# A change to a kernel

A Trainium2 kernel in raw Bass. Each change is traced through the code before it is run; then its result is given, and at the end why.

## The inputs

From the reference program:

~~~python
kernel_name = 'mk_seq_preln_d2_jaxref_r8_03c967'
~~~

The reference program's inputs, by name, type and shape:

~~~text
L0_attn_x: float32 [8, 512, 256]
L0_attn_W_dt: float32 [256, 256]
L0_attn_b_dt: float32 [256]
L0_attn_W_B: float32 [256, 256]
L0_attn_W_C: float32 [256, 256]
L0_attn_A_log: float32 [256]
L0_attn_D_skip: float32 [256]
L0_ffn_router_weight: float32 [64, 256]
L0_ffn_gate_up_proj: float32 [64, 256, 192]
L0_ffn_down_proj: float32 [64, 96, 256]
L1_attn_Wq: float32 [256, 2048]
L1_attn_bq: float32 [2048]
L1_attn_Wkd: float32 [256, 64]
L1_attn_bkd: float32 [64]
L1_attn_Wku: float32 [64, 1024]
L1_attn_bku: float32 [1024]
L1_attn_Wo: float32 [2048, 256]
L1_attn_bo: float32 [256]
L1_ffn_gate_W_packed: int32 [2048, 128]
L1_ffn_gate_scales: float32 [2048, 8]
L1_ffn_up_W_packed: int32 [2048, 128]
L1_ffn_up_scales: float32 [2048, 8]
L1_ffn_down_W_packed: int32 [256, 1024]
L1_ffn_down_scales: float32 [256, 64]
~~~

## The kernel

This version passes the check below. Parts that the changes do not touch are left out, as marked.

~~~python
from contextlib import ExitStack
import numpy as np
import concourse.bass as bass
from concourse import mybir
F32 = mybir.dt.float32
BF16 = mybir.dt.bfloat16
F16 = mybir.dt.float16
I32 = mybir.dt.int32
ALU = mybir.AluOpType
ACT = mybir.ActivationFunctionType
AX = mybir.AxisListType
ds = bass.ds
P = 128
NB, S, D = 8, 512, 256
T = NB * S
TT = S // P
DC = D // P
# ... lines 18 to 23 left out
NH, HD, NKV, LAT, SELD, SELK = 16, 128, 4, 64, 64, 64
# ... lines 25 to 43 left out
def stage1(nc, a, acc, xg, slots):
    xa = acc[0]
    with ExitStack() as st:
        sp = Space(nc, st, "s1_")
        sb, sem = sp.sb, sp.sem
        ident = sb("ident", [P, P])
# ... lines 50 to 103 left out
        before = sb("before", [P, NE], BF16)
# ... lines 105 to 153 left out
        o_done = sem("o_done")
# ... lines 155 to 208 left out
        def _(sy):
# ... lines 210 to 218 left out
            with sy.Fori(0, NB // 2) as i:
                for u in range(2):
                    sy.wait_ge(x_free, seq(i, u) + 1)
                    sy.dma_start(xb[:, u], one(x_v[ds(seq(i, u), 1)])).then_inc(x_in[u], 16)
            sy.wait_ge(blank_out, 16 * (NCH - 1))
        @block.gpsimd
        def _(po):
            po.sem_inc(x_free, 2)
            po.memset(blank[:], 0.0).then_inc(blank_done, 1)
            po.memset(ident[:], 0.0).then_inc(consts_pool, 1)
# ... lines 229 to 246 left out
            def front(n, u, m):
                po.wait_ge(veps_done, n)
                po.tensor_tensor(rstd[:], veps[:], half_neg[:], ALU.pow).then_inc(rstd_done, 1)
                po.wait_ge(xn_done, n)
                po.wait_ge(x_in[u], m * 16)
                po.tensor_tensor(xd[:, u], xn[:, u], dskip[:].unsqueeze(1).broadcast_to([P, TT, D]),
                                 ALU.mult).then_inc(dx_done, 1)
                po.wait_ge(dx_done, n)
                po.tensor_tensor(xd[:, u], xd[:, u], xb[:, u], ALU.add).then_inc(xd_done, 1)
                po.wait_ge(xd_done, n)
                po.sem_inc(x_free, 1)
                if not first(n):
                    po.wait_ge(h_done, (n - 1) * DC)
                for c in range(DC):
                    po.wait_ge(ub_done, (n - 1) * DC + c + 1)
                    po.tensor_tensor(ux[:, c], ub[:, c], xnt[:, c], ALU.mult).then_inc(ux_done, 1)
# ... lines 263 to 275 left out
        def _(ac):
# ... lines 277 to 281 left out
            def front(n, u, m):
                k = (n - 1) * DC
                if not first(n):
                    ac.wait_ge(ux_done, k)
                    ac.wait_ge(h_done, k)
                for c in range(DC):
                    ac.wait_ge(t_done, k + c + 1)
                    ac.copy(xnt[:, c], bank_t[c][:]).then_inc(xnt_done, 1)
                for c in range(DC):
                    ac.wait_ge(d_done, k + c + 1)
                    ac.activation(z[:, c], bank_d[c][:], ACT.Identity, bias=b_dt[:, c:c + 1]).then_inc(z_done, 1)
                for c in range(DC):
                    ac.wait_ge(z_done, k + c + 1)
                    ac.activation(az[:, c], z[:, c], ACT.Abs).then_inc(az_done, 1)
                for c in range(DC):
                    ac.wait_ge(az_done, k + c + 1)
                    ac.activation(ez[:, c], az[:, c], ACT.Exp, scale=-1.0).then_inc(ez_done, 1)
                for c in range(DC):
                    ac.wait_ge(ez_done, k + c + 1)
                    ac.activation(lz[:, c], ez[:, c], ACT.Ln, bias=1.0).then_inc(lz_done, 1)
                for c in range(DC):
                    ac.wait_ge(dt_done, k + c + 1)
                    ac.activation(abar[:, c], dt[:, c], ACT.Exp, scale=a_neg[:, c:c + 1]).then_inc(abar_done, 1)
            def back(n, u):
                for c in range(DC):
                    ac.wait_ge(t2_done, (n - 1) * DC + c + 1)
                    ac.copy(xn2t[:, c], bank_t[c][:]).then_inc(xn2t_done, 1)
# ... lines 309 to 312 left out
                ac.dma_start(one(xg_v[ds(n - 1, 1)]), rows[:]).then_inc(rows_out, 16)
                ac.dma_start(one(xa_v[ds(n - 1, 1)]), x1[:]).then_inc(xa_out, 16)
# ... lines 315 to 325 left out
        def _(pe):
            pe.wait_ge(consts_in, 16 * 7)
            pe.wait_ge(consts_pool, 13)
            def front(n, u, m):
                k = (n - 1) * DC
                pe.wait_ge(xn_done, n)
                for c in range(DC):
                    for t in range(TT):
                        mm = pe.transpose(bank_t[c][:, t * P:(t + 1) * P], xn[:, u, t, c * P:(c + 1) * P], ident[:])
                    mm.then_inc(t_done, 1)
                pe.wait_ge(xnt_done, k + DC)
                if not first(n):
                    pe.wait_ge(z_done, k)
                    pe.wait_ge(ub_done, k)
                    pe.wait_ge(acc_free, n - 1)
                for w, banks, done in ((w_dt, bank_d, d_done), (w_b, bank_b, b_done)):
                    for m in range(DC):
                        for c in range(DC):
                            mm = pe.matmul(banks[m][:], w[:, c, m * P:(m + 1) * P], xnt[:, c],
                                           start=(c == 0), stop=(c == DC - 1))
                        mm.then_inc(done, 1)
            def back(n, u):
# ... lines 348 to 350 left out
                for half in range(2):
# ... lines 352 to 356 left out
                    mm.then_inc(o_done, 1)
# ... lines 358 to 381 left out
                for half in range(2):
                    for gg in range(EG // 2):
                        g = half * (EG // 2) + gg
                        for t in range(TT):
                            mm = pe.matmul(bank_b[half][:, gg * 128:(gg + 1) * 128],
# ... lines 387 to 390 left out
            front(1, 0, 1)
            with pe.Fori(0, NB // 2 - 1) as i:
                for u in range(2):
                    front(seq(i, u) + 2, 1 - u, i + 1 + u)
                    back(seq(i, u) + 1, u)
            front(NB, 1, NB // 2)
# ... lines 397 to 399 left out
            for lo in range(LO):
                mm = pe.matmul(bank_t[0][:, 0:2 * NE], spread[:, lo],
                               slot_m[:, :, :, lo, :].rearrange("p g v e -> p v e g"),
                               start=(lo == 0), stop=(lo == LO - 1))
            mm.then_inc(fin_pe, 1)
        @block.vector
        def _(ve):
# ... lines 407 to 416 left out
            ve.tensor_reduce(same_e[:], ident[:].rearrange("p (h j) -> p j h", j=LO), AX.X, ALU.add).then_inc(same_done, 1)
            def alone(ve):
                ve.nop(nofuse=True)
            def norm(src, st_, mv_, ve_, rs_, dst, n, sems):
                s_stat, s_mv, s_ve, s_rs, s_out = sems
                for t in range(TT):
                    ve.bn_stats(st_[:, t], src(t)).then_inc(s_stat, 1)
                for t in range(TT):
                    ve.wait_ge(s_stat, (n - 1) * TT + t + 1)
                    alone(ve)
                    ve.bn_aggr(mv_[:, t], st_[:, t]).then_inc(s_mv, 1)
                ve.wait_ge(s_mv, n * TT)
                ve.tensor_scalar(ve_[:], mv_[:, :, 1], EPS, None, ALU.add).then_inc(s_ve, 1)
# ... lines 430 to 433 left out
            def front(n, u, m):
                k = (n - 1) * DC
                ve.wait_ge(x_in[u], m * 16)
                norm(lambda t: xb[:, u, t], stat, mv, veps, rstd, lambda t: xn[:, u, t], n,
                     (stat_done, mv_done, veps_done, rstd_done, xn_done))
                for c in range(DC):
                    ve.wait_ge(lz_done, k + c + 1)
                    ve.scalar_tensor_tensor(out=dt[:, c], in0=z[:, c], scalar=0.0, in1=lz[:, c],
                                            op0=ALU.max, op1=ALU.add).then_inc(dt_done, 1)
                for c in range(DC):
                    ve.wait_ge(dt_done, k + c + 1)
                    ve.wait_ge(b_done, k + c + 1)
                    ve.tensor_tensor(ub[:, c], bank_b[c][:], dt[:, c], ALU.mult).then_inc(ub_done, 1)
                for c in range(DC):
                    ve.wait_ge(ux_done, k + c + 1)
                    ve.wait_ge(abar_done, k + c + 1)
                    ve.tensor_tensor_scan(h[:, u, c], abar[:, c], ux[:, c], 0.0, ALU.mult, ALU.add).then_inc(h_done, 1)
            def back(n, u):
# ... lines 452 to 454 left out
                for half in range(2):
                    ve.wait_ge(o_done, (n - 1) * 2 + half + 1)
                    ve.wait_ge(xd_done, n)
                    t0 = half * 2
                    ve.tensor_tensor(x1[:, t0:t0 + 2].rearrange("p t d -> p (t d)"), bank_o[half][:],
                                     xd[:, u, t0:t0 + 2].rearrange("p t d -> p (t d)"), ALU.add).then_inc(x1_done, 1)
# ... lines 461 to 466 left out
                alone(ve)
                for t in range(TT):
                    ve.max(top8[:, t], lg[:, t]).then_inc(top_done, 1)
                for t in range(TT):
                    ve.wait_ge(top_done, (n - 1) * TT + t + 1)
                    alone(ve)
# ... lines 473 to 480 left out
                ve.tensor_reduce(esum[:], es[:], AX.X, ALU.add).then_inc(esum_done, 1)
# ... lines 482 to 487 left out
                ve.scalar_tensor_tensor(out=q0[:].rearrange("p t e -> p (t e)"), in0=sel[:].rearrange("p t e -> p (t e)"),
                                        scalar=-1024.0, in1=bank_o[1][:, 0:TT * NE], op0=ALU.mult, op1=ALU.add)\
                    .then_inc(q0_done, 1)
                ve.tensor_reduce(bsum[:], sel[:].rearrange("p t e -> p e t"), AX.X, ALU.add).then_inc(bsum_done, 1)
                ve.wait_ge(q0_done, n)
                ve.sem_inc(q_free, 1)
                ve.tensor_scalar(qi[:], q0[:], 1023.0, None, ALU.add).then_inc(qi_done, 1)
                ve.wait_ge(bsum_done, n)
                ve.tensor_tensor(before_f[:], before_f[:], bsum[:], ALU.add).then_inc(beforef_done, 1)
# ... lines 497 to 505 left out
                for t in range(TT):
# ... lines 507 to 513 left out
                    ve.tensor_scalar(oh_v[:, t, 1], oh_lo[:], tile_no[:, ds(m, 1)], None, ALU.mult).then_inc(v_done, 1)
                    ve.wait_ge(v_done, 2 * m + 2)
                for half in range(2):
                    ve.wait_ge(inv_done, (n - 1) * 2 + half + 1)
                    part = slot_acc[:, half * (EG // 2):(half + 1) * (EG // 2)].rearrange("p g v l e -> p (g v l e)")
                    ve.tensor_tensor(part, bank_b[half][:], part, ALU.add).then_inc(acc_done, 1)
                ve.wait_ge(acc_done, 2 * n)
                ve.sem_inc(acc_free, 1)
            front(1, 0, 1)
            with ve.Fori(0, NB // 2 - 1) as i:
                for u in range(2):
                    front(seq(i, u) + 2, 1 - u, i + 1 + u)
                    back(seq(i, u) + 1, u)
            front(NB, 1, NB // 2)
# ... lines 528 to 535 left out
            for lo in range(LO):
                ins = ve.tensor_copy(spread[:, lo, :, lo], same_hi[:])
# ... lines 538 to 541 left out
            ve.scalar_tensor_tensor(out=tid[:], in0=tokf[:, 1], scalar=float(P), in1=tokf[:, 0],
                                    op0=ALU.mult, op1=ALU.add).then_inc(fin, 1)
            ve.tensor_scalar(emp[:], tokf[:, 0], 0.5, float(2 * T), ALU.is_lt, ALU.mult).then_inc(fin, 1)
            ve.wait_ge(fin, 5)
            ve.tensor_scalar(gf[:], tid[:], -1.0, 0.0, ALU.add, ALU.max).then_inc(fin, 1)
            ve.scalar_tensor_tensor(out=sf[:], in0=tid[:], scalar=-1.0, in1=emp[:], op0=ALU.add, op1=ALU.add)\
# ... lines 548 to 554 left out
def stage2(nc, a, acc, xg, slots, wffn):
    R = 4
    PIECE = 3 * FN // NE
    with ExitStack() as st:
        sp = Space(nc, st, "s2_")
        sb, sem = sp.sb, sp.sem
        ident = sb("ident2", [P, P])
# ... lines 562 to 608 left out
        def known(e):
            return isinstance(e, int)
# ... lines 611 to 624 left out
        def _(sy):
            def load(e, j):
                sy.dma_start(w_gu[:, j], gu_v[ds(e, 1)].rearrange("o p c f -> (o p) c f")).then_inc(w_in[j], 16)
                sy.dma_start(w_dn[0:FF, j], dn_v[ds(e, 1)].rearrange("o f d -> (o f) d")).then_inc(w_in[j], 16)
# ... lines 629 to 638 left out
        def _(po):
            po.memset(ident[:], 0.0).then_inc(id0, 1)
            po.wait_ge(id0, 1)
            po.affine_select(out=ident[:], in_=ident[:], compare_op=ALU.not_equal, fill=1.0, base=0,
# ... lines 643 to 648 left out
            def scatter(e, j, i):
# ... lines 650 to 654 left out
                po.indirect_dma_start(acc[c], bass.IndirectOffsetOnAxis(ap=sidx[:, j], axis=0), ys[:, j], None,
                                      bounds_check=T - 1, oob_is_err=False, compute_op=ALU.add)\
# ... lines 657 to 667 left out
        def _(ac):
            def turned(e, j):
                ac.wait_ge(t_done, e + 1)
                ac.copy(xet[:, j % 2].rearrange("p c s -> p (c s)"), bank_t[j % 2][:, 0:DC * P]).then_inc(xet_done, 1)
# ... lines 672 to 674 left out
            def weigh(e, j):
                ac.wait_ge(y_done, e + 1)
                ac.activation(ys[:, j], bank_y[j % 2][:, 0:D], ACT.Copy, scale=xe[:, j, ds(e + D, 1)])\
                    .then_inc(ys_done, 1)
            def step(e, j, i):
                if not known(e) or e + 2 < NE:
                    turned(e + 2, j + 2)
# ... lines 682 to 685 left out
            turned(0, 0)
            turned(1, 1)
# ... lines 688 to 690 left out
        def _(pe):
            pe.wait_ge(id_done, 1)
            def turn(e, j, i):
                pe.wait_ge(xe_in[j % R], i * 16 + 16)
                for c in range(DC):
                    mm = pe.transpose(bank_t[j % 2][:, c * P:(c + 1) * P], xe[:, j % R, c * P:(c + 1) * P], ident[:])
                mm.then_inc(t_done, 1)
# ... lines 698 to 710 left out
            def step(e, j, i):
                if not known(e) or e + 2 < NE:
                    turn(e + 2, j + 2, i + (j + 2) // R)
# ... lines 714 to 716 left out
            turn(0, 0, 0)
            turn(1, 1, 0)
# ... lines 719 to 721 left out
        def _(ve):
            def gather_index(e, j):
                ve.tensor_copy(gidx[:, j], slots[:, ds(e, 1), 0]).then_inc(gidx_done, 1)
            def scatter_index(e, j):
                ve.tensor_copy(sidx[:, j], slots[:, ds(e, 1), 1]).then_inc(sidx_done, 1)
# ... lines 727 to 730 left out
            def dequantise(e):
                w = codes[:, ds(e * PIECE, PIECE)]
# ... lines 733 to 737 left out
                ve.tensor_scalar(va[:], mag[:], 2.0, -8.0, ALU.mult, ALU.add).then_inc(va_done, 1)
                ve.tensor_scalar(vd[:], sgn[:], -0.25, 1.0, ALU.mult, ALU.add).then_inc(vd_done, 1)
                ve.wait_ge(va_done, e + 1)
                ve.scalar_tensor_tensor(out=vb[:], in0=mag[:], scalar=-2.0, in1=va[:], op0=ALU.add, op1=ALU.max)\
# ... lines 742 to 749 left out
                ve.tensor_tensor(wffn[:, :, ds(e * PIECE, PIECE)], va[:],
                                 scales[:, ds(e * PIECE, PIECE)].unsqueeze(1).broadcast_to([P, 2, PIECE]),
# ... lines 752 to 768 left out
def stage3(nc, a, acc, wffn, out):
    H2 = HD // 2
    QS = float(HD) ** -0.5
    AUG = LAT + 1
    WIDE = S + (TT - 1) * P
    with ExitStack() as st:
        sp = Space(nc, st, "s3_")
        sb, sem = sp.sb, sp.sem
        ident = sb("ident3", [P, P])
# ... lines 778 to 780 left out
        wq = sb("wq", [P, DC, NH * HD])
        wqs = sb("wqs", [P, 4, DC, HD])
        wst = sb("wst", [P, 4, 2, 2, P])
        wqsel = sb("wqsel", [P, DC, SELD])
        wkd = sb("wkd", [P, DC, LAT])
        wkk = sb("wkk", [P, NKV, HD])
        wksel = sb("wksel", [P, SELD])
        bq = sb("bq", [P, NH])
        bk = sb("bk", [P, NKV])
        bkd = sb("bkd", [P, 1])
        bqsel = sb("bqsel", [P, 1])
        bksel = sb("bksel", [P, 1])
        rcos = sb("rcos", [P, S])
        rsin = sb("rsin", [P, S])
        wvo = sb("wvo", [P, NH // 2, D])
        obias = sb("obias", [P, D])
        bv_sb = sb("bv_sb", [P, NKV])
# ... lines 798 to 800 left out
        bnbuf4 = sb("bnbuf4", [P, TT, 6])
        mv3 = sb("mv3", [P, TT, 2])
        mv4 = sb("mv4", [P, TT, 2])
# ... lines 804 to 809 left out
        xo = sb("xo", [P, TT, D])
        x4 = sb("x4", [P, TT, D])
        xn4 = sb("xn4", [P, TT, D])
        xn3t = sb("xn3t", [P, DC, S])
        xn4t = sb("xn4t", [P, 2, S])
        kvdt = sb("kvdt", [P, S])
        kva = sb("kva", [P, TT, AUG])
        qsel = sb("qsel", [P, S])
        ksel = sb("ksel", [P, S])
        qst = sb("qst", [P, P])
        kr = sb("kr", [P, NKV, S])
        qa = sb("qa", [P, S])
        qb = sb("qb", [P, S])
# ... lines 823 to 831 left out
        ym = sb("ym", [P, TT, NH, LAT])
        gl, it = pr[:, 0:2], pr[:, 2:4]
        yt = qr[:].rearrange("p j n -> p (j n)").rearrange("p (s c q) -> p s c q", s=2, c=NH // 2)
        sr = sm
        eq, eo = pt[:, 0], pt[:, 1]
        ka, kb = qa, qb
        xs, ob = xin[0], xn4
        bvb = xn4[:, 0:2].rearrange("p t d -> p (t d)").rearrange("p (g q) -> p g q", g=NKV)
        bo_sb = x4[:, 0]
        wvt_sb = x4[:, 1].rearrange("p (g l) -> p g l", g=NKV)
        wo_sb = ym[:].rearrange("p t h l -> p (t h l)").rearrange("p (h d) -> p h d", h=NH)
        bq_ = sp.banks("bank3_q", 2)
        bs = sp.banks("bank3_s", 2)
        bp = sp.banks("bank3_p", 2)
        by = sp.banks("bank3_y", 2)
        names = """w3_in c0 c3 wvt_done wvo_done ob_ready obias_done xs_done xt_done stat3 agg3 ve3 rs3 xn3_done xo_done
            t3_done xn3t_done kvd_done kvdt_done kvt_done kva_done qk_done qksel_done k_done krope_a krope_done kr_done
            q_done qrope_a qrope_done qr_done s_done ttr_done exp_done tp_done pte_done pv_done rec_done norm_done
            yt_done yte_done o_done x4_done stat4 agg4 ve4 rs4 xn4_done t4_done xn4t_done
# ... lines 851 to 853 left out
        (w3_in, c0, c3, wvt_done, wvo_done, ob_ready, obias_done, xs_done, xt_done, stat3, agg3, ve3, rs3, xn3_done, xo_done,
         t3_done, xn3t_done, kvd_done, kvdt_done, kvt_done, kva_done, qk_done, qksel_done, k_done, krope_a,
         krope_done, kr_done, q_done, qrope_a, qrope_done, qr_done, s_done, ttr_done, exp_done, tp_done, pte_done,
         pv_done, rec_done, norm_done, yt_done, yte_done, o_done, x4_done, stat4, agg4, ve4, rs4, xn4_done,
# ... lines 858 to 867 left out
        def quads(eng, step):
            with eng.Fori(0, 3) as g:
                for j in range(4):
                    step(g, j)
            for j in range(4):
# ... lines 873 to 878 stand in the diff
            return [(o, TT - 1 - o) for o in range(TT)]
        block = nc.Block()
        block.__enter__()
        @block.sync
        def _(sy):
            for dst, src in ((wq[:], a["wq"].rearrange("(c p) n -> p c n", p=P)),
                             (wqsel[:], a["wqsel"].rearrange("(c p) n -> p c n", p=P)),
                             (wkd[:], a["L1_attn_Wkd"].rearrange("(c p) n -> p c n", p=P)),
                             (wkk[0:LAT], a["wkk"].rearrange("l (g n) -> l g n", g=NKV)),
                             (wksel[0:LAT], a["wksel"]),
                             (bq[:], a["bq"]), (bk[:], a["bk"]), (bkd[0:LAT], a["bkd"]),
                             (bqsel[0:SELD], a["bqsel"]), (bksel[0:SELD], a["bksel"]),
# ... lines 891 to 895 left out
            def load_x(b):
                if not isinstance(b, int):
                    sy.wait_ge(xo_done, b)
                    sy.wait_ge(xn3_done, b)
                for c in range(NCH):
                    sy.dma_start(xin[c][:], one(acc_v[c][ds(b, 1)])).then_inc(x_in[c], 16)
            def stage_q(g, j):
                sy.dma_start(wqs[:, j], wq[:, :, ds((g * 4 + j) * HD, HD)]).then_inc(wq_in[j], 16)
            def stage_ffn(g, j):
                for w in range(2):
                    sy.dma_start(wst[:, j, w], wffn[:, :, ds(w * FN + (g * 4 + j) * P, P)]).then_inc(wst_in[j], 16)
# ... lines 907 to 912 left out
            def sequence(b, more):
                if more:
# ... lines 915 to 919 left out
                if more:
# ... lines 921 to 927 left out
                if more:
# ... lines 929 to 932 left out
                sy.dma_start(one(out_v[ds(b, 1)]), ob[:]).then_inc(out_done, 16)
# ... lines 934 to 938 left out
        def _(po):
            po.memset(ident[:], 0.0).then_inc(c0, 1)
# ... lines 941 to 947 left out
            po.affine_select(out=ident[:], in_=ident[:], compare_op=ALU.not_equal, fill=1.0, base=0,
# ... lines 949 to 952 left out
                             base=(TT - 1) * P, pattern=[[-1, WIDE]], channel_multiplier=1).then_inc(c3, 1)
            po.sem_inc(qr_done, 1)
            po.sem_inc(kr_done, 1)
# ... lines 956 to 969 stand in the diff
                po.tensor_tensor(qr[:, j], qa[:], qb[:], ALU.add).then_inc(qr_done, 1)
            def attention(b):
                with po.Fori(0, 4) as g:
                    for j in range(4):
                        rotate(b, g, j)
            def second_norm(b):
                po.wait_ge(ve4, b + 1)
# ... lines 977 to 988 stand in the diff
        def _(ac):
            ac.sem_inc(exp_done, 2)
            ac.sem_inc(pte_done, 2)
            ac.sem_inc(yte_done, 2)
            ac.sem_inc(gelu_done, 2)
            ac.wait_ge(w3_in, 16 * N_W)
            for hp in range(NH // 2):
                ac.wait_ge(wvt_done, hp + 1)
                ac.copy(wvo[0:LAT, hp], bs[hp % 2][0:LAT, 0:D])
                ac.copy(wvo[LAT:P, hp], bs[hp % 2][0:LAT, D:2 * D]).then_inc(wvo_done, 1)
            def front(b):
# ... lines 1000 to 1011 stand in the diff
                ac.wait_ge(ms_done, b * 4 + i + 1)
                ac.wait_ge(qksel_done, b * 2 + 2)
                ac.copy(qst[0:SELD], qsel[0:SELD, ds(i * P, P)]).then_inc(qst_done, 1)
            def exponents(b, g, j, o):
# ... lines 1016 to 1018 left out
                ac.activation(pr[:, t, 0:n], sm[:, o % 2, 0:n], ACT.Exp, bias=nm[:, o % 2], scale=-1.0)\
                    .then_inc(exp_done, 1)
            def head(b, g, j):
                k = (b * 16 + g * 4 + j) * 4
                for o, t in tiles():
                    n = (t + 1) * P
                    ac.wait_ge(tp_done, k + o + 1)
                    ac.wait_ge(pv_done, k + o + 1)
                    ac.copy(pt[:, o % 2, 0:n], bp[o % 2][:, 0:n]).then_inc(pte_done, 1)
                    if o > 0 and following(g, j):
# ... lines 1029 to 1041 stand in the diff
                    ac.copy(xn4t[:, c], bp[c][:]).then_inc(xn4t_done, 1)
            def gelu(b, g, j):
                f = b * 16 + g * 4 + j
                ac.wait_ge(g_done, f + 1)
# ... lines 1046 to 1063 stand in the diff
                        select_query(b + 1, g)
                    gelu(b, g, j)
                quads(ac, chunk)
            with ac.Fori(0, NB - 1) as b:
# ... lines 1068 to 1070 left out
        def _(pe):
            pe.sem_inc(pv_done, 2)
            pe.sem_inc(o_done, 2)
# ... lines 1074 to 1077 left out
            for hp in range(NH // 2):
                if hp >= 2:
                    pe.wait_ge(wvo_done, hp - 1)
                for i in range(2):
                    h = hp * 2 + i
                    mm = pe.matmul(bs[hp % 2][0:LAT, i * D:(i + 1) * D], wvt_sb[:, h // G], wo_sb[:, h],
                                   start=(i == 0), stop=True, skip_group_check=True)
                mm.then_inc(wvt_done, 1)
            pe.wait_ge(ob_ready, NKV)
            for h in range(NH):
                mm = pe.matmul(bp[0][:, 0:D], bvb[:, h // G], wo_sb[:, h], start=(h == 0), stop=(h == NH - 1))
            mm.then_inc(ob_ready, 1)
            def front(b):
                pe.wait_ge(xn3_done, b + 1)
                for c in range(DC):
# ... lines 1093 to 1118 stand in the diff
                alone(pe)
                pe.matmul(bs[0][:], qst[0:SELD], ksel[0:SELD], start=True, stop=True).then_inc(ms_done, 1)
# ... lines 1121 to 1129 stand in the diff
                m = b * 16 + g * 4 + j
                n = (t + 1) * P
                if o == 0:
                    pe.wait_ge(qr_done, m + 1 + 1)
                pe.wait_ge(ttr_done, m * 4 + o + 1)
                pe.matmul(bs[o % 2][:, 0:n], qr[:, j, t * P:(t + 1) * P],
                          kr[:, ds(g, 1), 0:n].rearrange("p o n -> p (o n)"), start=True, stop=True)\
                    .then_inc(s_done, 1)
            def head(b, g, j):
                m = b * 16 + g * 4 + j
                k = m * 4
                def transpose(o, t):
                    pe.wait_ge(exp_done, k + o + 1 + 2)
                    pe.wait_ge(pte_done, k + o + 1)
                    for i in range(t + 1):
                        mm = pe.transpose(bp[o % 2][:, i * P:(i + 1) * P], pr[:, t, i * P:(i + 1) * P], ident[:])
                    mm.then_inc(tp_done, 1)
# ... lines 1147 to 1154 left out
                if not (isinstance(g, int) and g == 3 and j >= 2):
                    query(b, g + (j + 2) // 4, (j + 2) % 4)
                for o, t in tiles():
                    transpose(o, t)
                    if following(g, j):
                        scores(b, *following(g, j), o)
# ... lines 1161 to 1188 stand in the diff
                    for t in range(TT):
                        mm = pe.transpose(bp[c][:, t * P:(t + 1) * P], xn4[:, t, c::2], ident[:])
                    mm.then_inc(t4_done, 1)
                pe.wait_ge(xn4t_done, b * 2 + 2)
                for c in range(2):
                    pe.matmul(bp[c][:], zero_w[:], zero_m[:], start=True, stop=False, skip_group_check=True)
            def gate_up(b, g, j):
# ... lines 1196 to 1199 left out
                for w, banks, done in ((0, bq_, g_done), (1, by, u_done)):
# ... lines 1201 to 1203 left out
            def down(b, g, j):
                f = b * 16 + g * 4 + j
                pe.wait_ge(inter_done, f + 1 + 2)
                at = 2 * FN + (g * 2 + j // 2) * D
                for t in range(TT):
                    mm = pe.matmul(bp[t // 2][:, (t % 2) * D:(t % 2 + 1) * D], it[:, j % 2, t * P:(t + 1) * P],
                                   wffn[:, j % 2, ds(at, D)], start=False, stop=False, skip_group_check=True)
# ... lines 1211 to 1236 stand in the diff
                    pe.wait_ge(qksel_done, b * 2 + 4)
                    pe.wait_ge(kva_done, b + 2)
                gate_up(b, 0, 0)
                def chunk(g, j):
                    if j == 0 and more:
# ... lines 1242 to 1247 stand in the diff
                sequence(b, True)
            sequence(NB - 1, False)
        @block.vector
        def _(ve):
            ve.sem_inc(xs_done, 1)
            ve.sem_inc(x4_done, 2)
            ve.sem_inc(krope_done, 2)
            ve.sem_inc(qrope_done, 2)
# ... lines 1256 to 1263 left out
            for g in range(NKV):
                ve.tensor_copy(bvb[:, g], bv_sb[:, g:g + 1].broadcast_to([P, P])).then_inc(ob_ready, 1)
            ve.wait_ge(ob_ready, NKV + 1)
            ve.tensor_tensor(obias[:], bp[0][:, 0:D], bo_sb, ALU.add)\
                .then_inc(obias_done, 1)
            def sum_stats(b, t):
# ... lines 1270 to 1272 left out
                ins = ve.tensor_tensor(xs[:, t], xin[0][:, t], xin[1][:, t], ALU.add)
# ... lines 1274 to 1277 left out
                ve.bn_stats(bnbuf[:, t], xs[:, t]).then_inc(stat3, 1)
                ve.wait_ge(stat3, b * 4 + t + 1)
                alone(ve)
                ve.bn_aggr(mv3[:, t], bnbuf[:, t]).then_inc(agg3, 1)
            def first_norm(b):
                ve.wait_ge(agg3, b * 4 + 4)
                ve.tensor_scalar(veps3[:], mv3[:, :, 1], EPS, None, ALU.add).then_inc(ve3, 1)
# ... lines 1285 to 1288 left out
            def rotary(src, bias, ta, tb, done_a, done, n):
                ve.scalar_tensor_tensor(out=ta[:], in0=src[:], scalar=bias(0, P), in1=rcos[:], op0=ALU.add, op1=ALU.mult)\
                    .then_inc(done_a, 1)
                ve.scalar_tensor_tensor(out=tb[H2:P], in0=src[0:H2], scalar=bias(0, H2), in1=rsin[0:H2], op0=ALU.add,
# ... lines 1293 to 1300 stand in the diff
                    rotary(bq_[g % 2], lambda lo, hi: bk[lo:hi, g:g + 1], ka, kb, krope_a, krope_done, n)
            def query(b, g, j):
# ... lines 1303 to 1309 stand in the diff
                n = (t + 1) * P
                ve.wait_ge(s_done, k + o + 1)
                ve.wait_ge(exp_done, k + o + 1)
                alone(ve)
                ve.tensor_tensor_reduce(sm[:, o % 2, 0:n], bs[o % 2][:, 0:n], mask[:, t, 0:n], -QS, 3.0e38,
                                        ALU.add, ALU.min, nm[:, o % 2]).then_inc(ttr_done, 1)
            def head(b, g, j):
                m = b * 16 + g * 4 + j
                k = m * 4
                if not (isinstance(g, int) and g == 3 and j >= 2):
                    query(b, g + (j + 2) // 4, (j + 2) % 4)
# ... lines 1321 to 1323 left out
                ve.wait_ge(pv_done, k + 4 + 2)
                y = by[j % 2][:, 0:TT * AUG].rearrange("p (t l) -> p t l", l=AUG)
                ve.wait_ge(norm_done, m + 2)
                ve.reciprocal(rec[:], y[:, :, LAT]).then_inc(rec_done, 1)
# ... lines 1328 to 1345 stand in the diff
                ve.wait_ge(out_done, b * 16 + 16)
                for t in range(TT):
                    ins = ve.tensor_scalar(xn4[:, t], x4[:, t], mv4[:, t, 0:1], rstd4[:, t:t + 1], ALU.subtract, ALU.mult)
                ins.then_inc(xn4_done, 1)
            def select_start(b, i):
                ve.wait_ge(ms_done, b * 4 + i + 1 + 1)
                ve.tensor_tensor(s0[:], bs[0][:], causal[:, ds((TT - 1) * P - i * P, S)], ALU.add).then_inc(s0_done, 1)
            def select_round(b, i, r):
# ... lines 1354 to 1359 left out
                alone(ve)
                ve.max(m8[:], src).then_inc(mx_done, 1)
                ve.wait_ge(mx_done, n + 1)
                alone(ve)
                ve.match_replace(sr[:, r % 2], m8[:], src, GONE).then_inc(mr_done, 1)
            def select_end(b, i):
# ... lines 1366 to 1369 left out
                ve.tensor_tensor(eo, eq, offdiag[:, ds((TT - 1) * P - i * P, S)], ALU.mult).then_inc(eo_done, 1)
                ve.wait_ge(eo_done, n)
                ve.tensor_tensor(mask[:, ds(i, 1)].rearrange("p o n -> p (o n)"), eo,
                                 causal[:, ds((TT - 1) * P - i * P, S)], ALU.add).then_inc(mask_done, 1)
            def hidden(b, g, j):
                f = b * 16 + g * 4 + j
                ve.wait_ge(u_done, f + 1)
                ve.wait_ge(gelu_done, f + 1 + 2)
                ve.wait_ge(dn_done, f + 1)
                ve.tensor_tensor(it[:, j % 2], by[j % 2][:], gl[:, j % 2], ALU.mult).then_inc(inter_done, 1)
# ... lines 1380 to 1395 stand in the diff
                    head(b, g, j)
                    if more and isinstance(g, int):
                        sum_stats(b + 1, j)
# ... lines 1399 to 1411 stand in the diff
                        if j == 3:
                            select_end(b + 1, g)
                quads(ve, chunk)
                ve.wait_ge(dn_done, b * 16 + 16 + 2)
                ve.wait_ge(out_done, b * 16 + 16)
                for half in range(2):
                    t0 = half * 2
                    ve.tensor_tensor(ob[:, t0:t0 + 2].rearrange("p t d -> p (t d)"), bp[half][:],
                                     x4[:, t0:t0 + 2].rearrange("p t d -> p (t d)"), ALU.add).then_inc(fo_done, 1)
# ... lines 1421 to 1425 left out
def lay_out(inputs):
# ... lines 1427 to 1442 left out
    kd = NKV * HD
    a["wq"] = t["L1_attn_Wq"].reshape(D, NH, HD)[:, :, pair].reshape(D, NH * HD)
    a["wqsel"] = t["L1_attn_Wq"][:, :SELD]
    a["wkk"] = wku[:, :kd].reshape(LAT, NKV, HD)[:, :, pair].reshape(LAT, kd)
    a["wksel"] = wku[:, :SELD]
    a["wvt"] = wku[:, kd:].reshape(LAT, NKV, HD).transpose(2, 1, 0)
    a["bq"] = t["L1_attn_bq"].reshape(NH, HD)[:, pair].T
    a["bk"] = bku[:kd].reshape(NKV, HD)[:, pair].T
    a["bv"] = bku[kd:].reshape(NKV, HD).T
    a["bkd"] = t["L1_attn_bkd"][:, None]
    a["bqsel"] = t["L1_attn_bq"][:SELD, None]
    a["bksel"] = bku[:SELD, None]
# ... lines 1455 to 1485 left out
~~~

## The check

Each version is built for the chip and then run in the instruction-level simulator with its race detector on. The run must end, and the outputs must be finite and agree with the reference within bounds. A version can fail by a data race, a semaphore race, a deadlock, NaN or inf, wrong values, a read of memory that it has not written, or a refusal by the build. The simulator fills memory that was never written with NaN and refuses most reads of bytes that still belong to an earlier tile.

## Change 1, to the kernel above

~~~diff
--- before.py
+++ after.py
@@ -873,6 +873,10 @@
                 step(3, j)
         def alone(eng):
             eng.nop(nofuse=True)
+        def query_bank(g, j):
+            return bs[1] if isinstance(g, int) and g == 0 and j < 2 else bq_[j % 2]
+        def early(g, j):
+            return j // 2 if isinstance(g, int) and g == 3 and j % 2 == 0 else None
         def following(g, j):
             return None if isinstance(g, int) and g == 3 and j == 3 else (g + (j + 1) // 4, (j + 1) % 4)
         def tiles():
@@ -956,14 +960,14 @@
             def first_norm(b):
                 po.wait_ge(ve3, b + 1)
                 po.tensor_tensor(rstd3[:], veps3[:], half_neg[:], ALU.pow).then_inc(rs3, 1)
-            def front(b):
+            def keys(b, g):
+                po.wait_ge(krope_done, b * 4 + g + 1 + 2)
+                po.tensor_tensor(kr[:, g], ka[:], kb[:], ALU.add).then_inc(kr_done, 1)
+            def residual(b):
                 po.wait_ge(x4_done, b * 4 + 2)
                 po.wait_ge(xs_done, b + 2)
                 po.tensor_tensor(xo[:], xs[:], obias[:].unsqueeze(1).broadcast_to([P, TT, D]), ALU.add)\
                     .then_inc(xo_done, 1)
-                for g in range(NKV):
-                    po.wait_ge(krope_done, b * 4 + g + 1 + 2)
-                    po.tensor_tensor(kr[:, g], ka[:], kb[:], ALU.add).then_inc(kr_done, 1)
             def rotate(b, g, j):
                 c = g * 4 + j
                 po.wait_ge(qrope_done, b * 16 + c + 1 + 2)
@@ -977,12 +981,18 @@
                 po.tensor_tensor(rstd4[:], veps4[:], half_neg[:], ALU.pow).then_inc(rs4, 1)
             po.wait_ge(obias_done, 1)
             first_norm(0)
-            front(0)
+            for g in range(NKV):
+                keys(0, g)
+            residual(0)
             with po.Fori(0, NB - 1) as b:
                 attention(b)
                 first_norm(b + 1)
+                keys(b + 1, 0)
+                keys(b + 1, 1)
                 second_norm(b)
-                front(b + 1)
+                keys(b + 1, 2)
+                keys(b + 1, 3)
+                residual(b + 1)
             attention(NB - 1)
             second_norm(NB - 1)
         @block.scalar
@@ -1000,12 +1010,13 @@
                 for c in range(DC):
                     ac.wait_ge(t3_done, b * 2 + c + 1)
                     ac.copy(xn3t[:, c], bq_[c][:]).then_inc(xn3t_done, 1)
-            def front2(b):
+            def latents(b):
                 ac.wait_ge(kvd_done, b + 1)
                 ac.activation(kvdt[0:LAT], by[0][0:LAT, :], ACT.Identity, bias=bkd[0:LAT]).then_inc(kvdt_done, 1)
+            def selectors(b):
                 ac.wait_ge(qk_done, b + 1)
-                ac.activation(qsel[0:SELD], bs[0][0:SELD, :], ACT.Identity, bias=bqsel[0:SELD]).then_inc(qksel_done, 1)
-                ac.activation(ksel[0:SELD], bs[1][0:SELD, :], ACT.Identity, bias=bksel[0:SELD]).then_inc(qksel_done, 1)
+                ac.activation(qsel[0:SELD], bq_[0][0:SELD, :], ACT.Identity, bias=bqsel[0:SELD]).then_inc(qksel_done, 1)
+                ac.activation(ksel[0:SELD], bq_[1][0:SELD, :], ACT.Identity, bias=bksel[0:SELD]).then_inc(qksel_done, 1)
                 ac.wait_ge(kvt_done, b + 1)
                 ac.copy(kva[:, :, 0:LAT], by[1][:, 0:TT * LAT].rearrange("p (t l) -> p t l", l=LAT)).then_inc(kva_done, 1)
             def select_query(b, i):
@@ -1029,13 +1040,12 @@
                         exponents(b, *following(g, j), o - 1)
                 if following(g, j):
                     exponents(b, *following(g, j), TT - 1)
-            def turned(b):
-                for t in range(TT):
-                    for half in range(2):
-                        ac.wait_ge(yt_done, b * 8 + t * 2 + half + 1)
-                        ac.wait_ge(o_done, b * 4 + t + 1)
-                        ac.copy(yt[:, t % 2, half * 4:half * 4 + 4].rearrange("p c q -> p (c q)"), bp[half][:])\
-                            .then_inc(yte_done, 1)
+            def turned(b, t):
+                for half in range(2):
+                    ac.wait_ge(yt_done, b * 8 + t * 2 + half + 1)
+                    ac.wait_ge(o_done, b * 4 + t + 1)
+                    ac.copy(yt[:, t % 2, half * 4:half * 4 + 4].rearrange("p c q -> p (c q)"), bp[half][:])\
+                        .then_inc(yte_done, 1)
             def turned4(b):
                 for c in range(2):
                     ac.wait_ge(t4_done, b * 2 + c + 1)
@@ -1046,18 +1056,24 @@
                 ac.wait_ge(inter_done, f + 1)
                 ac.activation(gl[:, j % 2], bq_[j % 2][:], ACT.Gelu_apprx_tanh).then_inc(gelu_done, 1)
             front(0)
-            front2(0)
+            latents(0)
+            selectors(0)
             with ac.Fori(0, TT) as i:
                 select_query(0, i)
             def sequence(b, more):
                 for o in range(TT):
                     exponents(b, 0, 0, o)
                 quads(ac, lambda g, j: head(b, g, j))
+                turned(b, 0)
+                turned(b, 1)
                 if more:
                     front(b + 1)
-                turned(b)
+                turned(b, 2)
                 if more:
-                    front2(b + 1)
+                    latents(b + 1)
+                turned(b, 3)
+                if more:
+                    selectors(b + 1)
                 turned4(b)
                 def chunk(g, j):
                     if j == 0 and more:
@@ -1093,26 +1109,26 @@
                     for t in range(TT):
                         mm = pe.transpose(bq_[c][:, t * P:(t + 1) * P], xn3[:, t, c * P:(c + 1) * P], ident[:])
                     mm.then_inc(t3_done, 1)
-            def front2(b):
+            def latents(b):
                 pe.wait_ge(xn3t_done, b * 2 + 2)
                 alone(pe)
                 for c in range(DC):
                     mm = pe.matmul(by[0][0:LAT, :], wkd[:, c], xn3t[:, c], start=(c == 0), stop=(c == DC - 1))
                 mm.then_inc(kvd_done, 1)
-                pe.wait_ge(x4_done, b * 4 + 2)
-                alone(pe)
-                for c in range(DC):
-                    pe.matmul(bs[0][0:SELD, :], wqsel[:, c], xn3t[:, c], start=(c == 0), stop=(c == DC - 1))
+            def selectors(b):
+                for c in range(DC):
+                    pe.matmul(bq_[0][0:SELD, :], wqsel[:, c], xn3t[:, c], start=(c == 0), stop=(c == DC - 1))
                 pe.wait_ge(kvdt_done, b + 1)
                 alone(pe)
-                pe.matmul(bs[1][0:SELD, :], wksel[0:LAT], kvdt[0:LAT], start=True, stop=True).then_inc(qk_done, 1)
+                pe.matmul(bq_[1][0:SELD, :], wksel[0:LAT], kvdt[0:LAT], start=True, stop=True).then_inc(qk_done, 1)
                 for t in range(TT):
                     mm = pe.transpose(by[1][:, t * LAT:(t + 1) * LAT], kvdt[0:LAT, t * P:(t + 1) * P], ident[0:LAT, 0:LAT])
                 mm.then_inc(kvt_done, 1)
-                for g in range(NKV):
-                    pe.wait_ge(krope_done, b * 4 + g + 1)
-                    alone(pe)
-                    pe.matmul(bq_[g % 2][:], wkk[0:LAT, g], kvdt[0:LAT], start=True, stop=True).then_inc(k_done, 1)
+            def keys(b, g):
+                pe.wait_ge(qksel_done, b * 2 + 2)
+                pe.wait_ge(krope_done, b * 4 + g + 1)
+                alone(pe)
+                pe.matmul(bq_[g % 2][:], wkk[0:LAT, g], kvdt[0:LAT], start=True, stop=True).then_inc(k_done, 1)
             def select_scores(b, i):
                 pe.wait_ge(qst_done, b * 4 + i + 1)
                 pe.wait_ge(s0_done, b * 4 + i + 1)
@@ -1121,9 +1137,9 @@
             def query(b, g, j):
                 m = b * 16 + g * 4 + j
                 pe.wait_ge(wq_in[j], (b * 4 + g) * 16 + 16)
-                pe.wait_ge(qrope_done, m + 1)
-                for c in range(DC):
-                    mm = pe.matmul(bq_[j % 2][:], wqs[:, j, c], xn3t[:, c], start=(c == 0), stop=(c == DC - 1))
+                pe.wait_ge(qrope_done, m + (2 if query_bank(g, j) is bs[1] else 1))
+                for c in range(DC):
+                    mm = pe.matmul(query_bank(g, j)[:], wqs[:, j, c], xn3t[:, c], start=(c == 0), stop=(c == DC - 1))
                 mm.then_inc(q_done, 1)
             def scores(b, g, j, o):
                 t = TT - 1 - o
@@ -1161,28 +1177,42 @@
                     if o > 0:
                         values(*tiles()[o - 1])
                 values(*tiles()[TT - 1])
-            def output(b):
+            def turn(b, t):
+                for half in range(2):
+                    pe.wait_ge(yte_done, b * 8 + t * 2 + half + 1)
+                    for c in range(4):
+                        hp = half * 4 + c
+                        mm = pe.transpose(bp[half][:, c * P:(c + 1) * P],
+                                          ym[:, t, hp * 2:hp * 2 + 2].rearrange("p h l -> p (h l)"), ident[:])
+                    mm.then_inc(yt_done, 1)
+            def project(b, t):
+                pe.wait_ge(yte_done, b * 8 + t * 2 + 2 + 2)
+                pe.wait_ge(x4_done, b * 4 + t + 1)
+                for hp in range(NH // 2):
+                    mm = pe.matmul(bs[t % 2][:, 0:D], yt[:, t % 2, hp], wvo[:, hp], start=(hp == 0),
+                                   stop=(hp == NH // 2 - 1))
+                mm.then_inc(o_done, 1)
+            def output(b, more):
                 pe.wait_ge(norm_done, b * 16 + 16 + 2)
-                def turn(t):
-                    for half in range(2):
-                        pe.wait_ge(yte_done, b * 8 + t * 2 + half + 1)
-                        for c in range(4):
-                            hp = half * 4 + c
-                            mm = pe.transpose(bp[half][:, c * P:(c + 1) * P],
-                                              ym[:, t, hp * 2:hp * 2 + 2].rearrange("p h l -> p (h l)"), ident[:])
-                        mm.then_inc(yt_done, 1)
-                def project(t):
-                    pe.wait_ge(yte_done, b * 8 + t * 2 + 2 + 2)
-                    pe.wait_ge(x4_done, b * 4 + t + 1)
-                    for hp in range(NH // 2):
-                        mm = pe.matmul(bs[t % 2][:, 0:D], yt[:, t % 2, hp], wvo[:, hp], start=(hp == 0),
-                                       stop=(hp == NH // 2 - 1))
-                    mm.then_inc(o_done, 1)
-                turn(0)
-                for t in range(1, TT):
-                    turn(t)
-                    project(t - 1)
-                project(TT - 1)
+                turn(b, 0)
+                turn(b, 1)
+                project(b, 0)
+                if more:
+                    front(b + 1)
+                turn(b, 2)
+                project(b, 1)
+                if more:
+                    latents(b + 1)
+                turn(b, 3)
+                project(b, 2)
+                if more:
+                    selectors(b + 1)
+                    keys(b + 1, 0)
+                    keys(b + 1, 1)
+                project(b, 3)
+                if more:
+                    keys(b + 1, 2)
+                    keys(b + 1, 3)
             def turn4(b):
                 pe.wait_ge(xn4_done, b + 1)
                 for c in range(2):
@@ -1211,26 +1241,25 @@
                 mm.then_inc(dn_done, 1)
             pe.wait_ge(obias_done, 1)
             front(0)
-            front2(0)
+            latents(0)
+            selectors(0)
+            for g in range(NKV):
+                keys(0, g)
             with pe.Fori(0, TT) as i:
                 select_scores(0, i)
+            query(0, 0, 0)
+            query(0, 0, 1)
             def sequence(b, more):
                 alone(pe)
                 pe.wait_ge(kr_done, b * 4 + 4 + 1)
                 pe.wait_ge(kva_done, b + 1)
                 pe.wait_ge(s0_done, b * 4 + 4 + 1)
-                query(b, 0, 0)
-                query(b, 0, 1)
+                for o in range(TT):
+                    scores(b, 0, 0, o)
                 pe.wait_ge(fo_done, b * 2 + 2)
                 alone(pe)
-                for o in range(TT):
-                    scores(b, 0, 0, o)
                 quads(pe, lambda g, j: head(b, g, j))
-                if more:
-                    front(b + 1)
-                output(b)
-                if more:
-                    front2(b + 1)
+                output(b, more)
                 turn4(b)
                 if more:
                     pe.wait_ge(krope_done, b * 4 + 4 + 4 + 2)
@@ -1242,6 +1271,8 @@
                         select_scores(b + 1, g)
                     if not (isinstance(g, int) and g == 3 and j == 3):
                         gate_up(b, g + (j + 1) // 4, (j + 1) % 4)
+                    if more and early(g, j) is not None:
+                        query(b + 1, 0, early(g, j))
                     down(b, g, j)
                 quads(pe, chunk)
             with pe.Fori(0, NB - 1) as b:
@@ -1293,8 +1324,8 @@
                                         op1=ALU.mult).then_inc(done_a, 1)
                 ve.scalar_tensor_tensor(out=tb[0:H2], in0=src[H2:P], scalar=bias(H2, P), in1=rsin[H2:P], op0=ALU.add,
                                         op1=ALU.mult).then_inc(done, 1)
-            def keys(b):
-                for g in range(NKV):
+            def keys(b, *groups):
+                for g in groups:
                     n = b * 4 + g
                     ve.wait_ge(k_done, n + 1)
                     ve.wait_ge(kr_done, n + 1)
@@ -1303,7 +1334,9 @@
                 n = b * 16 + g * 4 + j
                 ve.wait_ge(q_done, n + 1)
                 ve.wait_ge(qr_done, n + 1)
-                rotary(bq_[j % 2], lambda lo, hi: bq[lo:hi, ds(g * 4 + j, 1)], qa, qb, qrope_a, qrope_done, n)
+                if query_bank(g, j) is bs[1]:
+                    ve.wait_ge(kr_done, b * 4 + 4 + 1)
+                rotary(query_bank(g, j), lambda lo, hi: bq[lo:hi, ds(g * 4 + j, 1)], qa, qb, qrope_a, qrope_done, n)
             def masked(b, g, j, o):
                 k = (b * 16 + g * 4 + j) * 4
                 t = TT - 1 - o
@@ -1328,18 +1361,17 @@
                 ve.wait_ge(rec_done, m + 1)
                 ve.tensor_tensor(ym[:, :, ds(g * 4 + j, 1)].rearrange("p t o l -> p t (o l)"), y[:, :, 0:LAT],
                                  rec[:].unsqueeze(2).broadcast_to([P, TT, LAT]), ALU.mult).then_inc(norm_done, 1)
-            def residual(b):
-                ve.wait_ge(xo_done, b + 1)
-                for t in range(TT):
-                    ve.wait_ge(o_done, b * 4 + t + 1 + 2)
-                    ve.tensor_tensor(x4[:, t], bs[t % 2][:, 0:D], xo[:, t], ALU.add).then_inc(x4_done, 1)
-                for t in range(TT):
-                    ve.wait_ge(x4_done, b * 4 + t + 1 + 2)
-                    ve.bn_stats(bnbuf4[:, t], x4[:, t]).then_inc(stat4, 1)
-                for t in range(TT):
-                    ve.wait_ge(stat4, b * 4 + t + 1)
-                    alone(ve)
-                    ve.bn_aggr(mv4[:, t], bnbuf4[:, t]).then_inc(agg4, 1)
+            def residual(b, t):
+                if t == 0:
+                    ve.wait_ge(xo_done, b + 1)
+                ve.wait_ge(o_done, b * 4 + t + 1 + 2)
+                ve.tensor_tensor(x4[:, t], bs[t % 2][:, 0:D], xo[:, t], ALU.add).then_inc(x4_done, 1)
+                ve.wait_ge(x4_done, b * 4 + t + 1 + 2)
+                ve.bn_stats(bnbuf4[:, t], x4[:, t]).then_inc(stat4, 1)
+                ve.wait_ge(stat4, b * 4 + t + 1)
+                alone(ve)
+                ve.bn_aggr(mv4[:, t], bnbuf4[:, t]).then_inc(agg4, 1)
+            def second_norm(b):
                 ve.wait_ge(agg4, b * 4 + 4)
                 ve.tensor_scalar(veps4[:], mv4[:, :, 1], EPS, None, ALU.add).then_inc(ve4, 1)
                 ve.wait_ge(rs4, b + 1)
@@ -1380,16 +1412,16 @@
             for t in range(TT):
                 sum_stats(0, t)
             first_norm(0)
-            keys(0)
+            keys(0, *range(NKV))
             with ve.Fori(0, TT) as i:
                 select_start(0, i)
                 for r in range(SELK // 8):
                     select_round(0, i, r)
                 select_end(0, i)
+            query(0, 0, 0)
+            query(0, 0, 1)
             def sequence(b, more):
                 ve.wait_ge(mask_done, b * 4 + 4)
-                query(b, 0, 0)
-                query(b, 0, 1)
                 for o in range(TT):
                     masked(b, 0, 0, o)
                 def step(g, j):
@@ -1399,13 +1431,20 @@
                 quads(ve, step)
                 if more:
                     first_norm(b + 1)
-                residual(b)
+                for t in range(TT - 1):
+                    residual(b, t)
                 if more:
-                    keys(b + 1)
+                    keys(b + 1, 0, 1)
+                residual(b, TT - 1)
+                second_norm(b)
+                if more:
+                    keys(b + 1, 2, 3)
                 def chunk(g, j):
                     if j == 0 and more:
                         select_start(b + 1, g)
                     hidden(b, g, j)
+                    if more and early(g, j) is not None:
+                        query(b + 1, 0, early(g, j))
                     if more:
                         for r in range(j * 2, j * 2 + 2):
                             select_round(b + 1, g, r)
~~~

### Trace

1. The hunks in order.
   - Helpers `query_bank` (bs[1] for g 0, j 0 or 1, else bq_[j % 2]) and `early` (g 3, j 0 or 2) are added.
   - Pool: `front` splits into `keys` and `residual`. Keys 0 and 1 run before `second_norm`, keys 2 and 3 after.
   - Scalar: `front2` splits into `latents` and `selectors`, which now read bq_[0] and bq_[1]. `turned` takes t and interleaves.
   - Tensor: the same split. `keys` waits on qksel_done. `query` writes `query_bank` with qrope_done at m+2 for bs[1]. `output` interleaves. Queries 0 and 1 leave `sequence` for the prologue and for chunks (3,0) and (3,2). The `scores` loop moves ahead of the fo_done wait.
   - Vector: `keys(b, *groups)`, a kr_done wait for bs[1] queries, `residual(b, t)`, `second_norm`, and early queries.

2. Does the selector move clash in bq_? The transposes of `front(b+1)` fill bq_[0] and bq_[1]. Tensor `latents` waits `xn3t_done, b * 2 + 2`, so both copies have ended before `selectors` writes bq_[0]. `keys` waits `qksel_done, b * 2 + 2` before overwriting either bank. The last attention query was rotated on Vector before `first_norm(b+1)` gives the xn3_done that `front` needs. The banks are free.

3. Does the interleaved output phase block? For b=0:
   - turn(0), turn(1): yte_done starts at 2; waits 1, 2, 3, 4, met by Scalar `turned(0)`.
   - project(0): yte 4, x4_done 1 against an initial 2.
   - turn(2): waits 5 and 6. project(1): yte 6, x4 2.
   - Scalar turned(2) waits o_done 3, which is 2 plus project(0). Scalar turned(3) waits 4, from project(1).
   - project(2): x4 3, from residual(0), which needs o_done 3. Selectors on Scalar follow turned(3), whose turn was issued before Tensor selectors.
   - Tensor keys 0 and 1 of b=1 wait krope_done 5 and 6, equal to the initial 2 plus 4 earlier. project(3) waits x4 4, from residual(1).
   - keys 2 waits krope 7, from Vector key 0, issued after residual(2). That needs project(2) only.
   - Pool adds keys 0 and 1, then waits ve4, which Vector gives before its keys 2 and 3. No cycle appears.

4. Do the relocated residual and key buffers clash? Vector key 0 waits kr_done n+1, and kr is overwritten only after k_done, behind every score matmul on Tensor. Pool `residual(b+1)` writes xo after x4_done `(b+1)*4+2`, that is after all four Vector residuals of b. Closed.

5. Early queries, b to b+1. At (3,0) Tensor writes bs[1] for m=(b+1)*16 after qrope_done m+2, so all earlier queries are rotated. The previous user of bs[1], project(3), was read by residual(b,3), which precedes xn4_done and `turn4`. select_scores uses only bs[0]. At (3,2) query 1 waits for m+2 with its own m, hence for query 0's rotary. Vector waits kr_done `(b+1)*4+5`, so the shared ka/qa is free of the keys. Closed. The sync staging of wqs stands in omitted lines and is not judged.

6. Does moving `scores` ahead of fo_done expose bp or pr? Scores write only bs. Exponents write pr, which `it` aliases, but they depend on scores, issued after the last `down` on Tensor, where the Trainium skill's TensorE page keeps matmuls in program order. Heads, which write bp, still follow the wait. Closed.

7. What lies between query 1 and the scores in the same bs[1]? `scores` writes `bs[o % 2]`, so o=1 writes bs[1]. Its waits are `qr_done, m + 1 + 1` at o=0 and `ttr_done, m * 4 + o + 1`.
   - Middle and last sequences: query(b+1,0,1) is rotated on Vector in chunk (3,2), ahead of hidden(3,3). Tensor `down(3,3)` waits for the inter_done of that hidden, then comes scores. Vector is strict FIFO, so bs[1] has been read. Ordered.
   - First sequence: there is no chunk. Tensor runs query(0,0,0) (qrope 2), query(0,0,1) (qrope 3), then kr_done 5, kva_done 1, s0_done 5. The s0_done count comes from select_start, ahead of both Vector queries.
   - scores o=0 waits qr_done 2: the initial 1 plus query 0's addition. scores o=1 waits ttr_done 2.

8. Does ttr_done hold it? Its initial increment is in omitted lines. Two bs banks with a wait of s+1 for score s fit an initial 2, as with exp_done (initial 2, waited at k+o+1) and x4_done. With 2 the o=1 wait is met at once. An initial 1 would demand masked(0), which follows query 1 on Vector, and would also serialise the two banks; the printed double-buffer pattern speaks against it.

9. Following the first trip: Vector's rotary of query 1 waits `qr_done, n + 1` = 2, the same count that releases Tensor's scores o=0. After that event Vector reads bs[1] in three operations while Tensor writes bs[0] and then bs[1]. No wait covers qrope_done 4 or qr_done 3 before the o=1 write. Before the change query 1 lived in bq_[1], so the gap did not matter. The Trainium skill's PSUM page calls a TensorE write beside a VectorE read of one bank and quadrant a collision.

10. The later sequences, the output phase and the selector banks close. The fault is the unordered rewrite of bs[1] by scores(0,0,0,1) against the Vector rotary of query(0,0,1), met in the first sequence. It rests on ttr_done starting at 2, which the surrounding counts support. The forecast is a data race in PSUM.

Verdict before the run: it fails with a data race (chance of passing: 27 in 100).

### Result

The version failed with a data race.

~~~text
PsumBankConflict: PSUM bank conflict (core 0): DVE READ(bank3_s1) and the earlier PE WRITE(bank3_s1) both use PSUM bank 3, partitions 0-31, and nothing orders them: the earlier instruction is PE instruction #1207 and engine DVE is only synchronized with PE instructions through #1205.
Prior Instruction I-4177 :  PE Matmult wait:S[s3_ttr_done]>=R[PE_tmp_4174] out=[dt.float32@bank3_s1_set:[[512, 128], [1, 384]]] in=[dt.float32@kr_set:[[2048, 128], [1, 384]], dt.float32@qr_set+256:[[2048, 128], [1, 128]]] start_tensor_calc=True stop_tensor_calc=True tile_size=(128, 128) tile_position=(0, 0)  update:S[s3_s_done]++1
Current Instruction I-6064 : DVE TensorScalarPtr wait:S[s3_kr_done]>=5 out=[dt.float32@qa_set:[[512, 128], [1, 512]]] in=[dt.float32@bank3_s1_set:[[512, 128], [1, 512]], dt.float32@bq_set+1:[[16, 128], [1, 1]], dt.float32@rcos_set:[[512, 128], [1, 512]]] op0=AluOpType.add reverse0=False op1=AluOpType.mult reverse1=False apply_transpose=False is_tensor_scalar_addr=False is_scalar_tensor_tensor=True is_tensor_tensor_scan=False negate_second_output=False  update:S[s3_qrope_a]++1
~~~

## Trying a fix

Steps 7 to 9 found it: I-4177 is the 384-column `scores(0, 0, 0, 1)`, I-6064 is the first rotary read of `query(0, 0, 1)` (`bq_set+1`), both in bs[1], `bank3_s1`. The PE must wait for that rotary: `qrope_done` starts at 2, so `b * 16 + 4` covers both early queries.

~~~diff
--- before.py
+++ after.py
@@ -1255,4 +1255,5 @@
                 pe.wait_ge(kva_done, b + 1)
                 pe.wait_ge(s0_done, b * 4 + 4 + 1)
+                pe.wait_ge(qrope_done, b * 16 + 4)
                 for o in range(TT):
                     scores(b, 0, 0, o)
~~~

The last rotary operation of query 1 brings `qrope_done` to `b * 16 + 4`, so every bs[1] read precedes the scores. Vector reaches that rotary without any score of this sequence; it needs only the keys and Pool's rotation of query 0, so no cycle arises. Query 2 is issued after the wait, so no uncounted increment races. The remaining risk is a second fault, chiefly in the omitted staging of `wqs` for the early queries. Chance of passing: 80 in 100.

The patched version passed the check.

The run confirms that `qrope_done` at `b * 16 + 4` orders the bank; the patched version was not run on a chip. The patch cures the fault. It also holds score o=0, which writes only bs[0], so the first sequence gives up its overlap with query 1's rotary; a wait at o=1 would do. The forecast's "it needs only the keys and Pool's rotation of query 0" is false: Vector also waits for `q_done`, and in its queue this rotary follows the selection rounds in the first sequence and `hidden(3,2)` later. None of these needs a score of this sequence, so there is still no cycle.

## Why change 1 failed

The rule that decides is on the Trainium skill's PSUM page: two engines that access one bank and quadrant need an order between them. By that page a chip can raise a collision and return wrong reads; the rotary could also read scores in place of the query.

Before the change query 1 lived in bq_[1], which scores never write. In later sequences `down(3,3)` waits for an inter_done that Vector gives after that rotary.

The trace in hindsight. Step 9 decided it, with step 7's first-trip trace. Step 8 rested on left-out lines for the initial ttr_done. The message supports its reading: with an initial 1, score o=1 would wait for `masked` at o=0, which follows query 1 on Vector, and the pair would be ordered. Step 5 left the sync staging of wqs unjudged; the pass of the patched version reports nothing there in the simulator.

To carry over. When a matmul result moves into a bank that the next phase also writes, check in the first sequence as well as the loop that the new writer is ordered after the last reader's completion, directly or through other waits, since a wait that orders it in later sequences may be absent after the prologue.
